# A change to a kernel

A Trainium2 kernel in Tile. Each change is traced through the code before it is run; then its result is given, and at the end why.

## The inputs

The reference program's inputs, by name, type and shape:

~~~text
x: float32 [4, 64, 64, 128]
L0_conv_in_proj_w: float32 [512, 128]
L0_conv_conv_w: float32 [256, 1, 3, 3]
L0_conv_conv_b: float32 [256]
L0_conv_x_proj_weight: float32 [4, 40, 256]
L0_conv_dt_projs_weight: float32 [4, 256, 8]
L0_conv_dt_projs_bias: float32 [4, 256]
L0_conv_A_logs: float32 [1024, 16]
L0_conv_Ds: float32 [1024]
L0_conv_out_norm_w: float32 [256]
L0_conv_out_norm_b: float32 [256]
L0_conv_out_proj_w: float32 [128, 256]
L1_conv_w1: float32 [128, 128, 16, 2]
L1_conv_w2: float32 [128, 128, 16, 2]
L1_conv_ff_w0: float32 [128, 512]
L1_conv_ff_b0: float32 [512]
L1_conv_ff_w1: float32 [512, 128]
L1_conv_ff_b1: float32 [128]
L1_conv_ln_g: float32 [128]
L1_conv_ln_b: float32 [128]
L2_conv_key_w: float32 [1, 16, 16, 9, 2]
L2_conv_key_skip_w: float32 [1, 16]
L2_conv_key_skip_b: float32 [16]
L2_conv_query_w: float32 [1, 16, 16, 9, 2]
L2_conv_query_skip_w: float32 [1, 16]
L2_conv_query_skip_b: float32 [16]
L2_conv_value_w: float32 [1, 16, 16, 9, 2]
L2_conv_value_skip_w: float32 [1, 16]
L2_conv_value_skip_b: float32 [16]
L2_conv_proj_w: float32 [16, 1, 32, 17, 2]
L2_conv_proj_skip_w: float32 [16, 1]
L2_conv_proj_skip_b: float32 [1]
L2_conv_norm1_g: float32 [1]
L2_conv_norm1_b: float32 [1]
L2_conv_attn_norm_g: float32 [1]
L2_conv_attn_norm_b: float32 [1]
L2_conv_norm2_g: float32 [1]
L2_conv_norm2_b: float32 [1]
L2_conv_mixer_w1: float32 [1, 1, 32, 17, 2]
L2_conv_mixer_skip_w1: float32 [1, 1]
L2_conv_mixer_skip_b1: float32 [1]
L2_conv_mixer_norm_g1: float32 [1]
L2_conv_mixer_norm_b1: float32 [1]
L2_conv_mixer_w2: float32 [1, 1, 32, 17, 2]
L2_conv_mixer_skip_w2: float32 [1, 1]
L2_conv_mixer_skip_b2: float32 [1]
L2_conv_mixer_norm_g2: float32 [1]
L2_conv_mixer_norm_b2: float32 [1]
L2_conv_mixer_out_g: float32 [1]
L2_conv_mixer_out_b: float32 [1]
L3_conv_qkv_w: float32 [384, 128]
L3_conv_qkv_b: float32 [384]
L3_conv_rpb: float32 [4, 13, 13]
L3_conv_proj_w: float32 [128, 128]
L3_conv_proj_b: float32 [128]
~~~

## The kernel

This version passes the check below. Parts that the changes do not touch are left out, as marked.

~~~python
import itertools
from contextlib import ExitStack
from copy import copy
import numpy as np
import concourse.bass as bass
import concourse.tile as tile
from concourse import mybir
from concourse.masks import make_identity
F32 = mybir.dt.float32
AF = mybir.ActivationFunctionType
ALU = mybir.AluOpType
AX = mybir.AxisListType
PSUM = bass.MemoryType.PSUM
P = 128
Q = 68
NB = 4
NT = 4096
DM = 128
NJ = NT // P
CH = 512
NCH = NT // CH
K4 = 4
WD = 32 * 129 * 16
NS = 16
DENSE = 6
class Shared:
    def __init__(self, tc, pool, A):
        nc = tc.nc
        self.nc, self.tc = nc, tc
        self.ident = pool.tile([P, P], F32, name="ident")
        make_identity(nc, self.ident)
        self.gmat = pool.tile([P, P], F32, name="gmat")
        nc.sync.dma_start(self.gmat, A["c_gmat"])
        self.eps5 = pool.tile([P, 1], F32, name="eps5")
        nc.vector.memset(self.eps5, 1e-5)
    def rstd(self, pool, var, shape, tag):
        r = pool.tile(shape, F32, name=tag)
        self.nc.scalar.activation(r, var, AF.Sqrt, bias=self.eps5[: shape[0]])
        self.nc.vector.reciprocal(r, r)
        return r
    def group_norm(self, src, psum, small, keep=None, tag="gt"):
        nc = self.nc
        st = small.tile([P, NCH, 6], F32, name="gn_st")
        for c in range(NCH):
            ps = psum.tile([P, CH], F32, name="gn_ps", tag=tag)
            for q in range(4):
                nc.tensor.transpose(ps[:, q * P : (q + 1) * P], src(4 * c + q), self.ident)
            nc.vector.bn_stats(st[:, c, :], ps)
            if keep is not None:
                nc.scalar.copy(keep[:, c * CH : (c + 1) * CH], ps)
        return self.group_scale(st, psum, small, tag)
    def group_scale(self, st, psum, small, tag, rstd=None):
        nc = self.nc
        mv = small.tile([P, 2], F32, name="gn_mv")
        nc.vector.bn_aggr(mv, st)
        g = psum.tile([P, 3], F32, name="gn_g", tag=tag)
        gm, gd, gv = g[:, 0:1], g[:, 1:2], g[:, 2:3]
        nc.tensor.matmul(gm, lhsT=self.gmat, rhs=mv[:, 0:1], start=True, stop=True)
        nc.vector.tensor_tensor(gd, mv[:, 0:1], gm, ALU.subtract)
        d = small.tile([P, 1], F32, name="gn_d")
        nc.vector.scalar_tensor_tensor(d, gd, gd, mv[:, 1:2], ALU.mult, ALU.add)
        nc.tensor.matmul(gv, lhsT=self.gmat, rhs=d, start=True, stop=True)
        s = (rstd or self.rstd)(small, gv, [P, 1], "gn_s")
        o = small.tile([P, 1], F32, name="gn_o")
        nc.vector.scalar_tensor_tensor(o, gm, -1.0, s, ALU.mult, ALU.mult)
        return s, o
def layer0(sh, A, x_in, x_out, scr, ahead):
    tc, nc = sh.tc, sh.nc
    with ExitStack() as ctx:
        pool = lambda name, bufs, **kw: ctx.enter_context(tc.tile_pool(name=name, bufs=bufs, **kw))
        wp = pool("l0w", 1)
        tmp = pool("l0tmp", 2)
        small = pool("l0small", 2)
# ... lines 74 to 97 left out
        def exp_rstd(pool, var, shape, tag):
            r = pool.tile(shape, F32, name=tag)
            nc.scalar.activation(r, var, AF.Ln, bias=sh.eps5[: shape[0]])
            nc.scalar.activation(r, r, AF.Exp, scale=-0.5)
            return r
        w_out = wp.tile([P, 2, P], F32, name="w_out")
        nc.sync.dma_start(w_out, A["out_proj"].rearrange("(s p) o -> p s o", p=P))
        A_neg = wp.tile([P, K4, 2, NS], F32, name="A_neg")
        nc.sync.dma_start(A_neg, A["A_logs"].rearrange("(k s p) n -> p k s n", k=K4, s=2))
        nc.scalar.activation(A_neg, A_neg, AF.Exp)
        nc.vector.tensor_scalar(A_neg, A_neg, -1.0, None, ALU.mult)
        D_sum = wp.tile([P, 2], F32, name="D_sum")
        nc.vector.tensor_reduce(D_sum, Ds.rearrange("p k s -> p s k"), AX.X, ALU.add)
        D_diag = wp.tile([P, 2, P], F32, name="D_diag")
        for s in range(2):
            nc.vector.tensor_scalar(D_diag[:, s, :], sh.ident, D_sum[:, s : s + 1], None, ALU.mult)
        taps = wp.tile([P, 2, 9, P], F32, name="taps")
        nc.sync.dma_start(taps, A["conv_rows"].partition_broadcast(P))
        for s in range(2):
# ... lines 117 to 123 stand in the diff
                    pm = bank("cv")
                dy, dx = divmod(t, 3)
                nc.tensor.matmul(
                    pm,
                    lhsT=taps[:, s, t, :],
                    rhs=xn[:, dy : dy + 8, dx : dx + 64],
# ... lines 130 to 136 stand in the diff
            later("act0", gather or by_columns, xo, scr(f"xw{b % 2}")[s], c, slots=10)
        def gates(b, c, v, bank, later, es=(None, None)):
            for s in range(2):
# ... lines 140 to 146 stand in the diff
            return xn
        def opening(bank, steps):
            pair = lambda name: tmp.tile([P, 2, CH], F32, name=name, tag="t4", bufs=4)
            waiting = {"dve": [], "act": []}
            def soon(place, f, *a, slots=1, **kw):
                if place == "dve" or f in gathers:
                    waiting[place[:3]].append(lambda: f(*a, **kw))
                else:
                    f(*a, **kw)
            now = lambda place, f, *a, slots=1, **kw: f(*a, **kw)
            wide = [None, None]
            def gather(xo, s, c):
                n = 4 if c < 4 else DENSE - 4
                first = c % 4 == 0
                if first:
# ... lines 162 to 165 left out
                if c % 4 == n - 1:
                    nc.sync.dma_start(
                        scr("xw0")[s].rearrange("p (w h) -> p w h", h=64)[:, :, 8 * c - 8 * n + 8 : 8 * c + 8],
                        t.rearrange("p h w -> p w h"),
                    )
            gathers = [lambda xo, dst, c, s=s: gather(xo, s, c) for s in range(2)]
            whole = lambda: tmp.tile([P, 2, CH, 4], F32, name="h", bufs=3).rearrange("p s t n -> p (s t n)")
            x = whole().rearrange("p (j d) -> p j d", d=DM)
            for c in range(NCH):
                nc.sync.dma_start(x[:, 4 * c : 4 * c + 4, :], tiles(x_in(0)[c * CH : (c + 1) * CH, :]))
            zeros = pair("zeros").rearrange("p s t -> p (s t)")[:, : WD // P]
            nc.vector.memset(zeros, 0.0)
            for name in ("W00", "W01", "W10", "W11"):
                for g in range(4):
                    nc.sync.dma_start(scr(name)[g].rearrange("(p f) -> p f", p=P), zeros)
            xt, v = whole(), whole()
            st = small.tile([P, NCH, 6], F32, name="gn_st")
            part = lambda t, c: t[:, c * CH : (c + 1) * CH]
            for c in range(NCH):
                pt = bank("gn_ps")
                for q in range(4):
                    nc.tensor.transpose(pt[:, q * P : (q + 1) * P], x[:, 4 * c + q, :], sh.ident)
                nc.vector.bn_stats(st[:, c, :], pt)
                nc.scalar.copy(part(xt, c), pt)
            s_, o_ = sh.group_scale(st, psm, small, "m", exp_rstd)
            grid = lambda t: t.rearrange("p (h w) -> p h w", w=64)
            xg, vg = grid(xt), grid(v)
            scaled = []
            def scale(c):
                nc.vector.tensor_scalar(part(xt, c), part(xt, c), s_, o_, ALU.mult, ALU.add)
                pv = bank("pv")
                nc.tensor.matmul(pv, lhsT=w_in[:, 1, :], rhs=part(xt, c), start=True, stop=True)
                nc.scalar.copy(part(v, c), pv)
            def padded(c):
                xn = rows()
                r0, r1 = max(8 * c - 1, 0), min(8 * c + 9, 64)
                for edge in ([0] if c == 0 else []) + ([9] if c == NCH - 1 else []):
                    nc.gpsimd.memset(xn[:, edge, :], 0.0)
                nc.gpsimd.tensor_copy(xn[:, r0 - 8 * c + 1 : r1 - 8 * c + 1, 1:65], xg[:, r0:r1])
                return xn
            def depthwise(c):
                both = pair("acc")
                acc = both[:, 0]
                ag = grid(acc)
                nc.vector.tensor_scalar(acc, part(v, c), dw[:, 4:5], None, ALU.mult)
                for t in (0, 1, 2, 3, 5, 6, 7, 8):
# ... lines 212 to 215 left out
                    src = vg[:, a + dy - 1 : z + dy - 1, w0 + dx - 1 : w1 + dx - 1]
                    nc.vector.scalar_tensor_tensor(out, src, dw[:, t : t + 1], out, ALU.mult, ALU.add)
                return both
            for c in range(2):
                scale(c)
            last = None
            for c in range(DENSE + 1):
                if c < DENSE:
                    if c + 2 < NCH:
                        scale(c + 2)
                    xn = padded(c)
                    pm = psy.tile([P, 2, 2 * P], F32, name=f"yT{c % 2}").rearrange("p r d -> p (r d)")
                    acc = depthwise(c)
                if last:
                    grown(0, c - 1, 0, last[0], soon, pair("e")[:, 0], gathers[0])
                    grown(0, c - 1, 1, last[1][:, 0], soon, last[1][:, 1], gathers[1])
# ... lines 232 to 238 stand in the diff
                    for f in waiting[place]:
                        f()
                    waiting[place].clear()
                for f in steps[c : c + 1]:
                    f()
            for c in range(DENSE + 2, NCH):
                nc.vector.tensor_scalar(part(xt, c), part(xt, c), s_, o_, ALU.mult, ALU.add)
            for c in range(DENSE, NCH):
                es = pair("e")
                for _ in gates(0, c, xg[:, 8 * c : 8 * c + 8], bank, now, (es[:, 0], es[:, 1])):
                    pass
            return [padded(c) for c in range(DENSE, NCH)]
# ... lines 251 to 258 stand in the diff
                yield "l"
                t = tmp.tile([P, 4, DM], F32, name="xs", tag="t2", bufs=4)
                nc.sync.dma_start(t, tiles(x_in(b)[c * CH : (c + 1) * CH, :]))
                yield "m"
                pt = bank("gn_ps")
                for q in range(4):
                    nc.tensor.transpose(pt[:, q * P : (q + 1) * P], t[:, q, :], sh.ident)
# ... lines 266 to 301 stand in the diff
            def product():
                nc.vector.scalar_tensor_tensor(e, v, bias, e, ALU.add, ALU.mult)
                nc.sync.dma_start(dst, e)
            later("act0", nc.scalar.activation, e, v, AF.Exp, scale=-1.0, bias=minus)
            (log, a), (exp, b), c = wait
            later(log, nc.scalar.activation, e, e, AF.Ln, bias=1.0, slots=a)
            later(exp, nc.scalar.activation, e, e, AF.Exp, scale=-1.0, slots=b)
            later("dve", product, slots=c)
            return e
        def by_columns(xo, dst, c):
            xw = tmp.tile([P, 64, 8], F32, name="xw", tag="t2", bufs=4)
            nc.scalar.copy(xw.rearrange("p w h -> p h w"), xo.rearrange("p (h w) -> p h w", w=64))
            nc.sync.dma_start(dst.rearrange("p (w h) -> p w h", h=64)[:, :, 8 * c : 8 * c + 8], xw)
        kept = []
        def after(b, st, later, bands):
            for c in bands:
                yield "l"
                rows = slice(c * CH, (c + 1) * CH)
                if kept:
                    y = kept.pop()
                else:
                    y = tmp.tile([P, 4, 2 * P], F32, name="yf", tag="t4", bufs=4)
                    nc.sync.dma_start(y, tiles(scr(f"y2{b % 2}")[rows, :]))
                z = tmp.tile([P, 2, CH], F32, name="zf", tag="t4", bufs=4)
                nc.sync.dma_start(z, scr(f"z{b % 3}")[:, :, rows].rearrange("s p t -> p s t"))
                mv = small.tile([P, 4, 2], F32, name="ln_mv")
                for q in range(4):
                    nc.vector.bn_aggr(mv[:, q, :], st[:, 4 * c + q])
# ... lines 330 to 339 stand in the diff
                    pt = spare("pg")
                    for q in range(4):
                        nc.tensor.transpose(pt[:, q * P : (q + 1) * P], y[:, q, s * P : (s + 1) * P], sh.ident)
                    norm = dict(scale=on_w[:, s : s + 1], bias=on_b[:, s : s + 1])
                    later("act0", nc.scalar.activation, yg[:, s, :], pt, AF.Identity, **norm)
                yield "f"
                xr = tmp.tile([P, 4, DM], F32, name="xr", tag="t2", bufs=4)
                nc.sync.dma_start(xr, tiles(x_in(b)[rows, :]))
                if b < NB - 1:
                    yield "g"
                nc.gpsimd.tensor_tensor(yg, yg, z, ALU.mult)
                yield "m"
                op = spare("op").rearrange("p (q d) -> p q d", q=4)
# ... lines 353 to 357 left out
                later("dve", residual, b, rows, xr, op, slots=2)
        def normed(y, mean, factor):
            nc.vector.scalar_tensor_tensor(y, y, mean, factor.to_broadcast([P, 2 * P]), ALU.subtract, ALU.mult)
        def residual(b, rows, xr, op):
            nc.vector.tensor_tensor(xr, xr, op, ALU.add)
            eng = nc.scalar if b == NB - 1 and rows.start <= CH else nc.sync
            eng.dma_start(tiles(x_out(b)[rows, :]), xr)
        def fetch(b, k, c):
            u = tmp.tile([P, 2, CH], F32, name="u")
            pc = NCH - 1 - c if k >= 2 else c
            nc.sync.dma_start(
                u, scr(f"xw{b % 2}" if k % 2 else f"xr{b % 2}")[:, :, pc * CH : (pc + 1) * CH].rearrange("s p t -> p s t")
            )
            return u, (u[:, :, ::-1] if k >= 2 else u)
        def inputs(k, c, u, par, spare):
            bd, Wd = scr(f"B{(NCH * k + c) % 3}"), scr(f"W{k // 2}{par}")
            delta = tmp.tile([P, 2, CH], F32, name="delta")
            du = tmp.tile([P, 2, CH], F32, name="du")
            bank = {}
            outer = spare if spare is any_bank else free_bank
            def project():
                bank["x"] = outer("xd_ps")[0:48, :]
                for s in range(2):
                    nc.tensor.matmul(bank["x"], lhsT=w_x[:, s, k, :], rhs=u[:, s, :], start=(s == 0), stop=(s == 1))
            def rows():
                nc.scalar.copy(xd[0:24, :], bank["x"][0:24, :])
                nc.sync.dma_start(bd, xd[8:24, :])
            def blocks():
                Ct = tmp.tile([48, 32, 16], F32, name="Ct", bufs=1)[32:48]
                nc.scalar.copy(Ct, bank["x"][32:48, :].rearrange("n (a t) -> n t a", t=32))
# ... lines 388 to 391 left out
            def step(s):
                bank[s] = spare("dp")
                nc.tensor.matmul(bank[s], lhsT=w_dt[:, k, s * P : (s + 1) * P], rhs=xd, start=True, stop=True)
            def grown(s):
                nc.scalar.activation(delta[:, s, :], bank[s], AF.Exp)
            def logged(s):
                nc.scalar.activation(delta[:, s, :], delta[:, s, :], AF.Ln, bias=1.0)
            def limited(s):
                nc.vector.scalar_tensor_tensor(delta[:, s, :], delta[:, s, :], 88.0, bank[s], ALU.min, ALU.max)
            def weigh(s):
                nc.gpsimd.tensor_tensor(du[:, s, :], delta[:, s, :], u[:, s, :], ALU.mult)
            do = dict(x=project, xc=rows, cc=blocks)
            for s in range(2):
                for name, f in dict(d=step, e=grown, l=logged, m=limited, du=weigh).items():
# ... lines 406 to 411 left out
        spare = lambda name: psm.tile([P, CH], F32, name=name, tag="m")
        free_bank = lambda name: psy.tile([P, 2, 2 * P], F32, name=f"yT{int(first_out)}").rearrange("p r d -> p (r d)")
        ring = [0]
        def any_bank(name):
            ring[0] += 1
            return spare(name) if ring[0] % 4 == 0 else psx.tile([P, CH], F32, name=name, tag="x")
        orders = [(0, 1, 3, 2)] + [(1, 3, 0, 2)] * (NB - 1)
        units = [(b, k, c) for b in range(NB) for k in orders[b] for c in range(NCH)]
# ... lines 420 to 438 left out
        def transposed():
            nonlocal copied
            todo, copied = copied, None
            pt = None
            if queue:
# ... lines 444 to 446 left out
                pt = ps.tile([P, 4, 2, P], F32, name="pt")
                for j in range(4):
                    t0 = q * P + j * 32
                    for s in range(2):
                        nc.tensor.transpose(
                            pt[:, j, s, :], G["h"][:, s, t0 : t0 + 32, :].rearrange("p t n -> p (t n)"), sh.ident
# ... lines 453 to 457 left out
            if pt is not None:
                hT = tmp.tile([P, 4, 2 * P], F32, name="hT")
                copied = G, q, hT
                return lambda: nc.scalar.copy(hT, pt.rearrange("p j s d -> p j (s d)"))
            return lambda: None
        def products(G, q, hT):
# ... lines 464 to 493 left out
            if G["g"] == 3 and q % 2:
# ... lines 495 to 500 left out
                if k == 2:
                    for r in range(2):
                        nc.vector.bn_stats(U["st"][:, 4 * U["pc"] + 2 * e + r, 0, :], y[:, 2 * e + r, :])
                if q == 3 and U["last"]:
                    kept.append(y)
                elif q == 3:
                    nc.sync.dma_start(U["dst"](k), y)
        order = {mybir.EngineType.PE, mybir.EngineType.Activation, mybir.EngineType.DVE, mybir.EngineType.Pool}
        sides = []
        taken = 0
        TABLE = {
            (6, "pe"): ("x",),
            (7, "act1"): ("xc", "cc"),
            (7, "pe"): ("d0",),
            (8, "act0"): ("e0",),
            (8, "act2"): ("l0",),
            (9, "dve"): ("m0",),
            (9, "pe"): ("d1",),
            (10, "act0"): ("e1",),
            (10, "act2"): ("l1",),
            (11, "dve"): ("m1",),
            (10, "pool"): ("du0",),
            (12, "pool"): ("du1",),
        }
        SIDE = dict(
# ... lines 526 to 538 stand in the diff
            todo.setdefault((slot + slots, place), []).append(lambda: f(*a, **kw))
        def flush(place, at=None):
            for f in todo.pop((slot if at is None else at, place), ()):
                f()
        def flush_all():
            for at in range(slot, slot + 6):
                for place in ("dve", "act0", "act1", "act2"):
                    flush(place, at)
        with tc.manual_schedule(engines=order):
# ... lines 548 to 560 stand in the diff
                pc = NCH - 1 - c if rev else c
                dst = lambda n, pc=pc, b=b: tiles(scr(f"y2{b % 2}" if n == 2 else f"y{n}")[pc * CH : (pc + 1) * CH, :])
                delta, du = ready
                if c == 0:
                    state = small.tile([P, 2, NS], F32, name="state")
                    nc.gpsimd.memset(state, 0.0)
                unit = dict(last=i == len(units) - 1, k=k, pos=pos, rev=rev, pc=pc, u=u, yT=[None, None], started=set(), st=ln_st, dst=dst)
                Ws = unit["Ws"] = {}
                do = None
                def steps(n, place):
                    if do is not None:
                        for name in TABLE.get((n, place), ()):
                            do[name]()
                if len(units) - 12 <= i < len(units) - 8:
                    load_part(nc, ahead["x"], x_out(0), i - len(units) + 12)
                for n in range(NS):
                    slot = NS * i + n
                    g, q = divmod(n, 4)
                    if q == 0:
# ... lines 580 to 585 left out
                        G = dict(unit=unit, g=g, h=h, q=0)
# ... lines 587 to 590 left out
                    for s in range(2):
                        dA = psx.tile([P, CH], F32, name="dA", tag="x")
                        nc.scalar.activation(dA, delta[:, s, :], AF.Exp, scale=A_neg[:, k, s, n : n + 1])
# ... lines 594 to 598 left out
                    copy = transposed() if slot >= LAG else (lambda: None)
                    copy()
                    steps(n, "act2")
                    flush("act2")
# ... lines 603 to 605 left out
                    if q == 3:
                        queue.append(G)
                        if c < NCH - 1:
                            nc.sync.dma_start(state[:, :, 4 * g : 4 * g + 4], h[:, :, CH - 1, :])
                    if i + 1 < len(units):
                        if n == 1:
                            u_next, v_next = fetch(*units[i + 1])
                            do, ready_next, bd_next, Wd_next = inputs(*units[i + 1][1:], v_next, (i + 1) % 2, spare)
                    steps(n, "pe")
                    steps(n, "pool")
                    if n == 10:
                        y = unit["y"] = tmp.tile([P, 4, 2 * P], F32, name="y", tag="t4", bufs=4)
                        if pos > 0:
                            prior = orders[b][pos - 1]
                            if (k - prior) % 2:
                                src = scr(f"y{prior}").rearrange("(w q r) d -> r w q d", w=64, r=2)
                                for r in range(2):
                                    nc.sync.dma_start(y[64 * r : 64 * r + 64], src[r, :, 4 * pc : 4 * pc + 4, :])
                            else:
# ... lines 625 to 635 stand in the diff
                            d.step()
                    sides = [d for d in sides if d.need]
                if i + 1 < len(units):
                    u, bd, Wd, ready = u_next, bd_next, Wd_next, ready_next
                if i % per == per - 1:
                    slot += 1
                    if b + 1 < NB:
                        for d in sides:
                            d.finish(flush_all)
                    if b + 1 < NB:
                        sides = [Side(after(b, ln_st, later, range(NCH)), 8 * 7, NS * (i + 1) + 8, (28 if b + 2 < NB else 22) * NS)]
                elif b == NB - 1 and i % per == 3 * per // 4:
                    done = [NS * (i + 1 + n) + 8 for n in range(NCH)]
                    sides.append(Side(after(b, ln_st, later, range(NCH - 1, -1, -1)), 8 * 6, done[0], 1, done))
            st = ahead["pool"].tile([P, NCH, 6], F32, name="gn_st")
            counted = iter(range(NCH))
            def count():
                for c in itertools.islice(counted, 1):
                    pt = psx.tile([P, CH], F32, name="gn_ps", tag="x")
                    for q in range(4):
                        nc.tensor.transpose(pt[:, q * P : (q + 1) * P], ahead["x"][:, 4 * c + q, :], sh.ident)
                    nc.vector.bn_stats(st[:, c, :], pt)
            while queue or copied:
                copy = transposed()
                count()
                copy()
            for c in range(NCH):
                count()
            ahead["norm"] = sh.group_scale(st, psx, ahead["pool"], "x", exp_rstd)
# ... lines 665 to 673 stand in the diff
        return self.need == "c" and self.run % 9 > 0
    def due(self, slot):
        wait = self.need == "l" and self.loads and slot < self.loads[0]
        return not wait and slot >= self.free_at and self.done * self.slots <= (slot - self.first) * self.count
    def step(self):
        if self.need == "l" and self.loads:
            self.loads.pop(0)
        self.done += 1
        self.run = self.run + 1 if self.need == "c" else 0
        self.need = next(self.pieces, None)
    def finish(self, flush):
        while self.need:
            flush()
            self.step()
        flush()
def layer1_weights(sh, A, wp, wq):
# ... lines 690 to 702 left out
    w["rows"] = wq.tile([P, 3, P], F32, name="rows1")
    nc.scalar.dma_start(w["rows"], A["l1_rows"].partition_broadcast(P))
# ... lines 705 to 707 left out
def layer1_spectrum(sh, w, pools, x_dram, x, norm, out):
    nc = sh.nc
    big, tmp, small, ps = pools["big"], pools["tmp"], pools["small"], pools["ps"]
    if norm is None:
        st = small.tile([P, NCH, 6], F32, name="gn_st")
        for c in range(NCH):
            pt = ps.tile([P, CH], F32, name="gn_ps", tag="a")
            for q in range(4):
                nc.tensor.transpose(pt[:, q * P : (q + 1) * P], x[:, 4 * c + q, :], sh.ident)
            nc.vector.bn_stats(st[:, c, :], pt)
            yield
        norm = sh.group_scale(st, ps, small, "a")
        yield
    s_, o_ = norm
    o8 = small.tile([P, 1], F32, name="o8")
    nc.vector.tensor_scalar(o8, o_, 8.0, None, ALU.mult)
# ... lines 724 to 726 left out
    for axis in range(2):
# ... lines 728 to 732 left out
        for g in range(NJ // 4):
# ... lines 734 to 736 left out
            nc.scalar.activation(
                U.rearrange("p c m l -> p (c m) l")[:, :, 8 * g : 8 * g + 8],
                pu.rearrange("p (l k) -> p k l", l=8),
                AF.Identity,
                scale=s_,
# ... lines 742 to 744 left out
        if axis == 0:
            out["xa"] = tmp.tile([P, NJ, DM], F32, name="xa")
# ... lines 747 to 759 left out
        for g in range(4):
            pt = ps.tile([P, 4, P], F32, name="pt", tag="a")
            for q in range(4):
                l0 = 4 * (4 * g + q)
                nc.tensor.transpose(pt[:, q, :], G[:, l0 : l0 + 4].rearrange("p l m c -> p (l m c)"), sh.ident)
            GT = tmp.tile([P, 4, P], F32, name="GT1", bufs=2)
            nc.scalar.copy(GT, pt)
# ... lines 767 to 785 left out
def layer1_feed(sh, w, pools, x, hT, x_out, last):
    nc = sh.nc
    big, small, ps = pools["big"], pools["small"], pools["ps"]
    def first(c):
        h1 = big.tile([P, 4, CH], F32, name="h1", bufs=2)
        for f in range(4):
            pf = ps.tile([P, CH], F32, name="pf", tag="a")
            nc.tensor.matmul(pf, lhsT=w["ff0"][:, f, :], rhs=hT[:, c * CH : (c + 1) * CH], start=True, stop=True)
            nc.scalar.activation(h1[:, f, :], pf, AF.Relu, bias=w["b0"][:, f : f + 1])
        return h1
    h1_next = first(0)
    for c in range(NCH):
        h1 = h1_next
        if c + 1 < NCH:
            h1_next = first(c + 1)
        yield
        po = ps.tile([P, 4, DM], F32, name="po", tag="b")
# ... lines 803 to 807 left out
        row = lambda n: w["rows"][:, n, :].unsqueeze(1).to_broadcast([P, 4, DM])
        h2 = big.tile([P, 4, DM], F32, name="h2", bufs=2)
        nc.vector.tensor_tensor(h2, po, row(0), ALU.add)
        st = small.tile([P, 4, 6], F32, name="ln_st")
        mv = small.tile([P, 4, 2], F32, name="ln_mv")
        for q in range(4):
            nc.vector.bn_stats(st[:, q, :], h2[:, q, :])
            nc.vector.bn_aggr(mv[:, q, :], st[:, q, :])
        r = sh.rstd(small, mv[:, :, 1], [P, 4], "ln_r")
        for q in range(4):
            nc.vector.tensor_scalar(
                h2[:, q, :], h2[:, q, :], mv[:, q, 0:1], r[:, q : q + 1], ALU.subtract, ALU.mult
# ... lines 820 to 834 left out
def layer1(sh, A, x_in, x_out, l2w, wt, ahead):
    tc, nc = sh.tc, sh.nc
    with ExitStack() as ctx:
# ... lines 838 to 841 left out
        pools |= {"small": pool("l1small", 2), "ps": pool("l1ps", 4, space=PSUM)}
        hT = pools["tmp"].tile([P, NT], F32, name="hT")
        w = layer1_weights(sh, A, pools["tmp"], pools["big"])
        engines = {mybir.EngineType.SP}
        x, norm, fed = ahead["x"], ahead["norm"], iter(())
        setup = iter(())
        with tc.manual_schedule(engines=engines):
            for b in range(NB + 1):
                out = dict(b=b, hT=hT if b == 0 else None)
                if b < NB:
                    spectrum = layer1_spectrum(sh, w, pools, x_in(b), x, norm, out)
                    pieces = 32 + 9 * (norm is None)
                else:
                    spectrum, pieces = iter(()), 0
                turns = 2 * NCH if b > 0 else 1
                for n in range(turns):
                    next(fed, None)
                    for _ in range(pieces * n // turns, pieces * (n + 1) // turns):
                        next(spectrum)
                        next(setup, None)
                for _ in itertools.chain(spectrum, fed):
# ... lines 863 to 865 left out
                if b == 1:
                    ahead["close"]()
# ... lines 868 to 870 left out
                if b + 1 < NB:
                    x, norm = pools["big"].tile([P, NJ, DM], F32, name="x1", bufs=2), None
                    load_image(nc, x, x_in(b + 1))
            for _ in setup:
                pass
        return w2
def layer2_weights(sh, A, wp, setup, ps, wt, w):
    nc = sh.nc
    def load(name, shape, src, pool=wp, eng=nc.sync):
        w[name] = pool.tile(shape, F32, name=name)
        eng.dma_start(w[name], src)
        return w[name]
    load("an", [P, P], A["c_an2"])
    load("quad", [P, 2, Q], A["c_quad"].rearrange("q c m -> c q m"))
    load("gram", [P, 4, 2, 66], A["c_gram"].rearrange("v q c m -> c v q m"))
    load("sy", [Q, 256], A["c_sy2"])
    load("bd", [P, 2, P], A["c_bd2"].rearrange("q k m -> k q m"))
    load("tok", [P, P], A["c_tok"])
    qc = load("qcol", [Q, 8], A["c_qcol"], setup)
    sc = load("scol", [P, 3, 6], A["c_scol"], setup)
    load("scal", [P, 16], A["l2_scal"].partition_broadcast(P))
    rows = load("rows16", [P, 6, 16], A["l2_rows"].partition_broadcast(P), setup)
    for n in (1, 2):
        load(f"mix{n}", [Q, 32], A[f"mix{n}"])
# ... lines 895 to 978 left out
class Pace:
    def __init__(self, nc):
        self.nc, self.free, self.t, self.first, self.aside = nc, {}, 0.0, None, False
# ... lines 982 to 993 left out
        self.free[name] = end
        if self.aside:
            return
        self.first = self.first or name
# ... lines 998 to 1009 left out
    def in_turn(self, works, together):
        works, active, now = iter(works), [], 0.0
        while True:
# ... lines 1013 to 1021 left out
            done = next(a[2], None)
# ... lines 1023 to 1031 left out
def layer2_image(sh, w, pools, x_in, x_out, scr, wt, parity, beside):
    nc = sh.nc
    big, tmp, small, ps = pools
# ... lines 1035 to 1048 left out
    def token_stats(src, st=None):
# ... lines 1050 to 1055 left out
        pm = held([P, 2, NJ], "in_pm")
# ... lines 1057 to 1071 left out
        nc.scalar.activation(sc, var, AF.Sqrt, bias=sh.eps5)
# ... lines 1073 to 1090 left out
    def dft_y(src, scale=None, then=None):
# ... lines 1092 to 1140 left out
    def at(t, u, g0):
# ... lines 1142 to 1152 left out
    s_, o_ = sh.group_scale(gst, ps, small, "a")
# ... lines 1154 to 1160 left out
    st = own([P, NJ, 6], "in_st")
    def scaled(g):
        if g % 2 == 0:
            return
        n = g // 2
        c = C4[n]
        xc = xg[:, c, :]
        eng = nc.vector if n in (2, 3) else nc.gpsimd
        nc.aside = n not in (2, 3)
        eng.tensor_tensor(xc, xc, so[:, 0:1, :].to_broadcast([P, 8, DM]), ALU.mult)
        eng.tensor_tensor(xc, xc, so[:, 1:2, :].to_broadcast([P, 8, DM]), ALU.add)
        rows = slice(1024 * n, 1024 * n + 1024)
        nc.sync.dma_start(scr_x[rows, :].rearrange("(j p) d -> p j d", p=P), xc)
        nc.aside = False
        if n > 0:
            counted(st, xg, range(8 * n - 8, 8 * n))
# ... lines 1177 to 1238 left out
    for v, r0, r1 in ((1, 0, 8), (2, 8, 9), (0, 9, 16), (3, 16, 17), (0, 17, 24), (1, 24, 32), (None, 0, 0)):
# ... lines 1240 to 1263 left out
    for n, (t1, t2) in enumerate(((0, 1), (1, 0), (2, 3))):
# ... lines 1265 to 1376 left out
    st = own([P, NJ, 6], "in_st")
# ... lines 1378 to 1397 left out
    def spectral(src, mix, beside=()):
# ... lines 1399 to 1415 left out
        st = own([P, NJ, 6], "in_st")
# ... lines 1417 to 1437 left out
    sp, st = yield from spectral(z, w["mix1"], residual())
# ... lines 1439 to 1461 left out
    def grown():
        for n, c in enumerate(C4):
            nc.gpsimd.tensor_scalar(m[:, c, :], m[:, c, :], scal(10), None, ALU.mult)
            yield
    sp, st = yield from spectral(m, w["mix2"], grown())
# ... lines 1467 to 1469 left out
    st = own([P, NJ, 6], "in_st")
# ... lines 1471 to 1481 left out
    for n, c in enumerate(C4):
        rows = slice(1024 * n, 1024 * n + 1024)
# ... lines 1484 to 1493 left out
def layer2(sh, w, wp, x_in, x_out, scr, wt):
    tc, nc = sh.tc, sh.nc
    with ExitStack() as ctx:
# ... lines 1497 to 1506 left out
        tmp, small, big = pool("l2tmp", 1), pool("l2small", 1), pool("l2big", 1)
# ... lines 1508 to 1511 left out
        free = [0, 1]
# ... lines 1513 to 1519 left out
def layer3(sh, A, x_in, out, v_pads):
    tc, nc = sh.tc, sh.nc
    tt = nc.vector.tensor_tensor
    with ExitStack() as ctx:
# ... lines 1524 to 1526 left out
        for name, shape, src in (
            ("qkv", [P, 3 * P], A["qkv_w"]),
            ("qkv_b", [P, 3], A["qkv_b"]),
            ("v_b", [P, P], A["v_b"].partition_broadcast(P)),
            ("rpb", [P, 2, 196], A["rpb"]),
            ("proj", [P, P], A["proj_w"]),
# ... lines 1533 to 1536 left out
        scale = 32**-0.5
# ... lines 1538 to 1549 left out
        big, tmp, small = pool("l3big", 2), pool("l3tmp", 2), pool("l3small", 4)
# ... lines 1551 to 1554 left out
        def front(b):
            ring = itertools.count()
            def bank(name):
                if b == 0 and next(ring) % 3:
                    return psS.tile([P, 2, CH], F32, name="ps3")[:, 0, :]
                return psM.tile([P, CH], F32, name=name, tag="m")
            x = big.tile([P, NJ, DM], F32, name="x3")
            load_image(nc, x, x_in(b))
            xn = big.tile([P, NT], F32, name="xn3")
# ... lines 1564 to 1573 left out
            s_, o_ = sh.group_scale(st, psM, small, "m")
# ... lines 1575 to 1579 left out
            for c in range(NCH):
# ... lines 1581 to 1591 left out
                rows = v_pads[b % 2][3 + 8 * c : 11 + 8 * c, 3:67, :].rearrange("(q r) c d -> r c q d", r=2)
# ... lines 1593 to 1595 left out
            for c in range(NCH):
# ... lines 1597 to 1600 left out
                nc.scalar.activation(
# ... lines 1602 to 1604 left out
                    bias=w["qkv_b"][:, 1:2],
                )
                yield
        def queries(b, by):
# ... lines 1609 to 1613 left out
            nc.scalar.activation(
# ... lines 1615 to 1617 left out
                bias=qb,
                scale=scale,
            )
            V = tmp.tile([98, 8, 2, P], F32, name="V3", bufs=3)
            for bx in range(8):
                for half in range(2):
                    r0 = 8 * by + 7 * half
                    nc.sync.dma_start(V[:, bx, half, :], v_pads[b % 2][r0 : r0 + 7, 8 * bx : 8 * bx + 14, :])
            return q, V
        def transpose(U, e, copy):
            pt = psT.tile([98, 2, 2, P], F32, name="pt3")
            for half in range(2):
                for hp in range(2):
                    nc.tensor.transpose(pt[:, half, hp, :], U["S"][:, e, hp, 98 * half : 98 * half + 98], sh.ident)
            U["PT"][e] = tmp.tile([98, 2, 2, P], F32, name="PT3", bufs=4)
            copy(U["PT"][e], pt)
# ... lines 1634 to 1649 left out
        later = []
        pieces = iter(())
        with tc.manual_schedule(engines=engines):
            for _ in front(0):
                pass
            rows = {0: queries(0, 0)}
            for s in range(NU + 6):
# ... lines 1657 to 1688 left out
                if s < NU:
# ... lines 1690 to 1696 left out
                    mx = small.tile([P, 4], F32, name="mx3")
                    nc.vector.tensor_reduce(mx, S.rearrange("p e h k -> p (e h) k"), AX.X, ALU.max, negate=True)
                    units[s] = dict(S=S, mx=mx, V=V, PT=[None, None])
                for f in later:
                    f()
                later = []
                if s - 5 in units:
# ... lines 1704 to 1719 left out
                    if o2 == 3:
# ... lines 1721 to 1724 left out
                        later.append(lambda a=(ob, oy, OT): project(*a))
                if p == 7 and b + 1 < NB and s < NU:
                    pieces = front(b + 1)
                if b2 == 2 and p < 30 and s < NU:
                    rows[s // 4 + 1] = queries(b, by + 1)
                next(pieces, None)
                if p == 31 and b + 1 < NB:
                    for _ in pieces:
                        pass
                    rows[s // 4 + 1] = queries(b + 1, 0)
                rows.pop(s // 4 - 1, None)
            for f in later:
                f()
def network(tc, A, out):
    nc = tc.nc
    with ExitStack() as ctx:
        const = ctx.enter_context(tc.tile_pool(name="const", bufs=1))
        dram = ctx.enter_context(tc.tile_pool(name="dram", bufs=1, space=bass.MemoryType.DRAM))
        sh = Shared(tc, const, A)
        x1, x2, x3 = ([dram.tile([NT, DM], F32, name=f"x{n}_{b}") for b in range(NB)] for n in (1, 2, 3))
        scr = [dram.tile([NT, DM], F32, name=f"scr{n}") for n in range(4)]
# ... lines 1746 to 1749 left out
        l0 |= {f"B{n}": dram.tile([NS, CH], F32, name=f"l0_B{n}") for n in range(3)}
        early = ExitStack()
        pool = early.enter_context(tc.tile_pool(name="l1x", bufs=1, side="right"))
        ahead = dict(pool=pool, x=pool.tile([P, NJ, DM], F32, name="x1"), close=early.close)
        layer0(sh, A, lambda b: A["x"][b], lambda b: x1[b], l0.__getitem__, ahead)
        l2w = ctx.enter_context(tc.tile_pool(name="l2w", bufs=1, reuse_waits="tile"))
        w2 = layer1(sh, A, lambda b: x1[b], lambda b: x2[b], l2w, wt, ahead)
        layer2(sh, w2, l2w, lambda b: x2[b], lambda b: x3[b], lambda n: scr[n], wt)
        v_pads = [dram.tile([70, 70, DM], F32, name=f"l3_v{n}") for n in range(2)]
        layer3(sh, A, lambda b: x3[b], lambda b: out[b], v_pads)
def constants():
# ... lines 1761 to 1765 left out
    c["c_sy1"] = np.kron(np.eye(4), np.stack([np.cos(a) * al, -np.sin(a) * al], 2).reshape(64, 32).T)
# ... lines 1767 to 1772 left out
    for blk, part in enumerate((0, 1, 1, 0)):
        quad[0, :, blk] = (cs, -sn)[part][:, :17]
        quad[1, :, blk] = (-sn, -cs)[part][:, :17]
    c["c_quad"] = quad.reshape(2, 128, Q)
# ... lines 1777 to 1791 left out
    c["c_sy2"] = sy.reshape(Q, 256)
# ... lines 1793 to 1803 left out
    c["c_qcol"] = qc.reshape(Q, 8)
# ... lines 1805 to 1816 left out
def lay_out(i):
# ... lines 1818 to 1820 left out
    col = lambda v: v.reshape(-1, P).T
    a["l0_cols"] = cat(
        [
# ... lines 1824 to 1827 left out
            i["L0_conv_conv_w"].reshape(2, P, 9)[1],
# ... lines 1829 to 1834 left out
    a["dt_bias"] = i["L0_conv_dt_projs_bias"].reshape(1, K4, 2 * P)
    a["A_logs"] = i["L0_conv_A_logs"]
    a["out_proj"] = i["L0_conv_out_proj_w"].T
    a["conv_rows"] = i["L0_conv_conv_w"].reshape(2, P, 9).transpose(0, 2, 1)
# ... lines 1839 to 1844 left out
    a["l2_scal"] = cat(
        [
            L2[k].reshape(1)
# ... lines 1848 to 1854 left out
    a["l2_rows"] = np.stack(
        [
            L2[k].reshape(-1).repeat(1 if L2[k].size == 16 else 16)
# ... lines 1858 to 1860 left out
    def quad(blocks):
        q = np.zeros((4, 17) + blocks[0].shape[1:], np.float32)
        for n, v in enumerate(blocks):
            q[n, : len(v)] = v
        return q.reshape((Q,) + q.shape[2:])
# ... lines 1866 to 1880 left out
    for n0, key in ((0, "query"), (5, "key")):
        wt = L2[f"{key}_w"][0].transpose(1, 2, 0, 3)
        sw, sb = L2[f"{key}_skip_w"][0], L2[f"{key}_skip_b"]
        for part in range(2):
            qk[:, 0:2, n0 + 2 * part] = wt[:, 1:, :, part].reshape(P, 1, 16)
# ... lines 1886 to 1894 left out
            qk[[0, 64], 2, 10] = sb
        else:
            qk[64, 2, 5:7] = sb
    a["l2_qk"] = qk
    a["qkv_w"] = i["L3_conv_qkv_w"].T
    a["qkv_b"] = col(i["L3_conv_qkv_b"])
    a["v_b"] = i["L3_conv_qkv_b"][2 * P :]
    rpb = np.full((2, 2, 8, 8, 14, 14), -1e30, np.float32)
    for r in range(8):
        for c in range(8):
            rpb[:, :, r, c, r : r + 7, c : c + 7] = i["L3_conv_rpb"].reshape(2, 2, 13, 13)[:, :, 3:10, 3:10]
    a["rpb"] = rpb.transpose(1, 2, 3, 0, 4, 5).reshape(P, 2, 196)
# ... lines 1907 to 1912 stand in the diff
    from concourse.bass_utils import run_bass_kernel_spmd
    nc = bacc.Bacc("TRN2", target_bir_lowering=False, num_devices=1)
    arrays, A = {}, {}
    for name, a in {**constants(), **lay_out({k: np.asarray(v) for k, v in inputs.items()})}.items():
        arrays[f"in_{name}"] = a
        A[name] = nc.dram_tensor(f"in_{name}", a.shape, mybir.dt.from_np(a.dtype), kind="ExternalInput").ap()
    out = nc.dram_tensor("out", (4, NT, DM), F32, kind="ExternalOutput").ap()
    with tile.TileContext(nc) as tc:
        network(tc, A, out)
    r = run_bass_kernel_spmd(nc, [arrays], core_ids=[0])
    return r.results[0]["out"].reshape(4, 64, 64, DM)
~~~

## The check

Each version is built for the chip and then run in the instruction-level simulator with its race detector on. The run must end, and the outputs must be finite and agree with the reference within bounds. A version can fail by a data race, a semaphore race, a deadlock, NaN or inf, wrong values, a read of memory that it has not written, or a refusal by the build. The simulator fills memory that was never written with NaN and refuses most reads of bytes that still belong to an earlier tile. Tile gives a tile its slot at its first write; tiles of one tag take their slots in the order in which the code first writes them, while other ready work may be reordered; a deadlock over slots is found when the kernel is built.

## Change 1, to the kernel above

~~~diff
--- before.py
+++ after.py
@@ -117,7 +117,7 @@
             tap = taps[:, s]
             nc.vector.tensor_tensor(tap, tap, w_in[:, s : s + 1, :].to_broadcast([P, 9, P]), ALU.mult)
         tiles = lambda ap: ap.rearrange("(q p) d -> p q d", p=P)
-        def conv(xn, s, bank):
+        def conv(xn, s, bank, out):
             for t in range(9):
                 yield "c"
                 if t == 0:
@@ -130,7 +130,7 @@
                     start=(t == 0),
                     stop=(t == 8),
                 )
-            return pm
+            out.append(pm)
         def grown(b, c, s, pm, later, e=None, gather=None):
             bias = conv_b[:, s : s + 1], conv_nb[:, s : s + 1]
             xo = silu(pm, *bias, scr(f"xr{b % 2}")[s, :, c * CH : (c + 1) * CH], later, (("act0", 2), ("act0", 3), 4), e)
@@ -140,7 +140,7 @@
                 yield "z"
                 zp = bank("zp")
                 nc.tensor.matmul(zp, lhsT=w_in[:, 2 + s, :], rhs=v, start=True, stop=True)
-                silu(zp, 0.0, 0.0, scr(f"z{b % 3}")[s, :, c * CH : (c + 1) * CH], later, (("act1", 1), ("act2", 1), 2), es[s])
+                silu(zp, 0.0, 0.0, scr(f"z{b % 3}")[s, :, c * CH : (c + 1) * CH], later, (("act0", 2), ("act0", 3), 4), es[s])
         def rows():
             xn = tmp.tile([P, 10, 66], F32, name="xn", bufs=3)
             nc.gpsimd.memset(xn[:, :, 0:66:65], 0.0)
@@ -232,7 +232,7 @@
                 if c < DENSE:
                     for _ in gates(0, c, xg[:, 8 * c : 8 * c + 8], bank, soon):
                         pass
-                    for _ in conv(xn, 0, lambda name: pm):
+                    for _ in conv(xn, 0, lambda name: pm, []):
                         pass
                     last = pm, acc
                 for place in ("dve", "act"):
@@ -251,8 +251,8 @@
         def rest(tiles, bank, later):
             for c, xn in enumerate(tiles, DENSE):
                 for s in range(2):
-                    pm = yield from conv(xn, s, bank)
-                    grown(0, c, s, pm, later)
+                    yield from conv(xn, s, bank, out := [])
+                    grown(0, c, s, out[0], later)
         def before(b, bank, later):
             st = small.tile([P, NCH, 6], F32, name="gn_st")
             for c in range(NCH):
@@ -266,36 +266,28 @@
                 later("dve", lambda c=c, pt=pt: nc.vector.bn_stats(st[:, c, :], pt))
             yield "m"
             s_, o_ = sh.group_scale(st, psm, small, "m", exp_rstd)
-            xn, ahead = None, rows()
-            nc.gpsimd.memset(ahead[:, 0, :], 0.0)
-            for c in range(NCH + 1):
-                behind, xn = xn, ahead
-                if c < NCH:
-                    yield "l"
-                    t = tmp.tile([P, 4, DM], F32, name="xt", tag="t2", bufs=4)
-                    nc.sync.dma_start(t, tiles(x_in(b)[c * CH : (c + 1) * CH, :]))
-                    if c < NCH - 1:
-                        ahead = rows()
-                    else:
-                        nc.gpsimd.memset(xn[:, 9, :], 0.0)
-                    yield "x"
-                    pt = bank("x_ps")
-                    for q in range(4):
-                        nc.tensor.transpose(pt[:, q * P : (q + 1) * P], t[:, q, :], sh.ident)
-                    grid = pt.rearrange("p (h w) -> p h w", w=64)
-                    parts = [(xn[:, 1:9, 1:65], grid)]
-                    if c > 0:
-                        parts.append((behind[:, 9:10, 1:65], grid[:, 0:1]))
-                    if c < NCH - 1:
-                        parts.append((ahead[:, 0:1, 1:65], grid[:, 7:8]))
-                    for dst, src in parts:
-                        later("dve", nc.vector.tensor_scalar, dst, src, s_, o_, ALU.mult, ALU.add)
-                    yield from gates(b, c, xn[:, 1:9, 1:65], bank, later)
-                if c == 0:
-                    continue
+            def load(c):
+                xn = tmp.tile([P, 10, 66], F32, name="xn", bufs=3)
+                nc.sync.dma_start(xn, A["x_t"][b, :, 8 * c : 8 * c + 10, :])
+                return xn
+            def scaled(xn, c, r0, r1):
+                inner = xn[:, max(r0, int(c == 0)) : min(r1, 10 - int(c == NCH - 1)), 1:65]
+                nc.scalar.activation(inner, inner, AF.Identity, scale=s_, bias=o_)
+            yield "l"
+            ahead = load(0)
+            yield "x"
+            later("act2", scaled, ahead, 0, 0, 10)
+            for c in range(NCH):
+                xn = ahead
+                yield from gates(b, c, xn[:, 1:9, 1:65], bank, later)
                 for s in range(2):
-                    pm = yield from conv(behind, s, bank)
-                    grown(b, c - 1, s, pm, later)
+                    for t, piece in enumerate(conv(xn, s, bank, out := [])):
+                        yield piece
+                        if c < NCH - 1 and (s, t) == (0, 0):
+                            ahead = load(c + 1)
+                        if c < NCH - 1 and s == 1 and t == 1:
+                            later("act2", scaled, ahead, c + 1, 0, 10)
+                    grown(b, c, s, out[0], later)
         def silu(v, bias, minus, dst, later, wait, e=None):
             if e is None:
                 e = tmp.tile([P, CH], F32, name="e", tag="t2", bufs=4)
@@ -330,10 +322,10 @@
                 rs = small.tile([P, 4], F32, name="ln_r")
                 later("act1", nc.scalar.activation, rs, mv[:, :, 1], AF.Ln, bias=sh.eps5)
                 yield "n"
-                nb = spare("nb")[:, 0:4]
+                nb = small.tile([P, 4], F32, name="nb")
                 nc.scalar.activation(nb, rs, AF.Exp, scale=-0.5)
                 for q in range(4):
-                    later("dve", normed, y[:, q, :], mv[:, q, 0:1], nb[:, q : q + 1])
+                    later("dve", normed, y[:, q, :], mv[:, q, 0:1], nb[:, q : q + 1], slots=1 + q // 1)
                 yg = tmp.tile([P, 2, CH], F32, name="yg", bufs=2)
                 for s in range(2):
                     yield "m"
@@ -526,13 +518,13 @@
             m={0, 1, 2, 4, 5, 11, 12, 13, 14, 15},
             x={0, 1, 4, 5, 11, 12, 13, 14, 15},
             n={0, 1, 2, 3, 4, 11, 12, 14, 15},
-            z={0, 1, 2, 3, 4, 11, 12, 13, 14, 15},
+            z={13, 1},
             c={11},
             g={7},
             f=(),
             l=(),
         )
-        SPACE = dict(m=1, x=1, n=1, z=2, c=3, g=0)
+        SPACE = dict(m=1, x=1, n=1, z=4, c=3, g=0)
         todo = {}
         slot = 0
         def later(place, f, *a, slots=1, **kw):
@@ -548,13 +540,13 @@
             idle = lambda: None
             left = opening(any_bank, [idle, fetched, idle, begun, grown_steps, readied])
             u, ready, bd, Wd, Bb = (got[n] for n in ("u", "ready", "bd", "Wd", "Bb"))
-            sides.append(Side(rest(left, spare, later), 18 * len(left), 0, 2 * NS * len(left)))
+            sides.append(Side(rest(left, spare, later), 18 * len(left), 0, 2 * NS * len(left), taps=True))
             for i, (b, k, c) in enumerate(units):
                 if i % per == 0:
                     ln_st = small.tile([P, NJ, 1, 6], F32, name="ln_st")
                     first = len(left) if b == 0 else 0
                     if b + 1 < NB:
-                        sides.insert(len(sides) if b == 0 else 0, Side(before(b + 1, spare, later), 17 + 8 * 22, NS * (i + first), (28 - first) * NS))
+                        sides.insert(len(sides) if b == 0 else 0, Side(before(b + 1, spare, later), 19 + 8 * 20, NS * (i + first), (27 - first) * NS, taps=True))
                 first_out = i > 0 and rev
                 rev = k >= 2
                 pos = orders[b].index(k)
@@ -625,11 +617,14 @@
                                 nc.sync.dma_start(y, dst(prior))
                     inside = [d for d in sides if d.inside]
                     free = not inside and slot >= taken
-                    for d in inside or [d for d in sides if free and n in SIDE[d.need] and d.due(slot)][:1]:
+                    for d in inside or [d for d in sides if free and d.need != "n" and n in SIDE[d.need] and d.due(slot)][:1]:
                         taken = slot + SPACE[d.need]
                         d.free_at = slot + 1
                         d.step()
                     for d in sides:
+                        if d.need == "n" and n in SIDE["n"] and d.due(slot) and (inside or not any(o.taps for o in sides)):
+                            d.free_at = slot + 4
+                            d.step()
                         if d.need in ("f", "l") and d.due(slot):
                             if d.need == "l":
                                 d.free_at = slot + 3
@@ -665,9 +660,9 @@
             for d in sides:
                 d.finish(flush_all)
 class Side:
-    def __init__(self, pieces, count, first, slots, loads=()):
+    def __init__(self, pieces, count, first, slots, loads=(), taps=False):
         self.pieces, self.count, self.first, self.slots, self.loads = pieces, count, first, slots, list(loads)
-        self.done, self.run, self.free_at = 0, 0, first
+        self.done, self.run, self.free_at, self.taps = 0, 0, first, taps
         self.need = next(pieces)
     @property
     def inside(self):
@@ -1907,6 +1902,7 @@
     a["proj_w"] = i["L3_conv_proj_w"].T
     a["proj_b"] = i["L3_conv_proj_b"]
     a["x"] = i["x"].reshape(4, NT, DM)
+    a["x_t"] = np.pad(i["x"].reshape(4, 64, 64, DM).transpose(0, 3, 1, 2), ((0, 0), (0, 0), (1, 1), (1, 1)))
     return {k: np.ascontiguousarray(v) for k, v in a.items()}
 def kernel(**inputs):
     import concourse.bacc as bacc
~~~

### Trace

1. The hunks in diff order.
 - `conv` hands `pm` back through a list.
 - `silu` for z uses act0 +1, +2, +3 and dve +4.
 - The `opening` and `rest` callers of `conv` are adapted.
 - `before` drops its second transposing pass. It loads `xn` (tag "xn", 3 buffers) from the new `x_t` and scales it in place on ScalarE through act2.
 - `nb` moves from a PSUM "m" bank to `small`; the `normed` calls are spread over slots +1 to +4.
 - `SIDE["z"]` becomes {13, 1}, and `SPACE["z"]` becomes 4.
 - The Side counts change: 19+8*20 pieces over (27-first)*NS slots, with a `taps` flag.
 - "n" pieces are stepped in the second loop.
 - `lay_out` adds `x_t`.

2. `conv(xn, s, bank, out := [])`: an unparenthesised walrus is legal as a positional argument. `out.append(pm)` runs after matmul t=8, and `grown` reads `out[0]` after the generator ends. This closes.

3. `x_t` has shape (4, 128, 66, 66), and rows `8*c : 8*c + 10` reach 66 at c=7. Scaling covers columns 1:65, rows 1:10 at c=0, 0:10 in the middle and 0:9 at c=7, so the padding stays zero. Each tile holds its own halo rows. The values are right.

4. Is an `xn` tile read before it is scaled? The "x" piece at slot t queues `scaled` for act2 at t+1. `flush("act2")` stands before the side loop, so the z matmul, at t+1 or later, follows it in code order. For c+1, `scaled` is queued after piece (1,1), with seven tap pieces still to come. The load is issued after piece (0,0). All of this is ordered.

5. Operands: ScalarE takes [P,1] scale and bias operands, and an in-place SBUF access is allowed. `nb` in SBUF is legal for VectorE. `rs` is emitted one slot after "l" and "n" waits three slots. The `normed` call for q=3 is queued for +4, and `free_at = slot + 4` holds the next transposing piece until then. The position of `flush("dve")` is in lines left out; the transposes need it ahead of the side loop.

6. PSUM "m" banks: the buffer count is left out. zp is held to +4, and `SPACE` z=4 keeps the next z away until then; the removal of `nb` and `x_ps` lowers demand. Nothing printed shows a cycle. The "t4" tiles yf and zf may wait longer for "n", but a pool allocates from free slots, and two running `y` tiles fit beside them.

7. Does the new pace finish `before(1)` in time? `fetch(*units[i + 1])` runs at n == 1 of unit 31, slot 497, taking the 32 units per image from `units`. There units[32] is (1, 1, 0), so it reads `xw1[:, :, 0:512]`: columns w=0..7 with every h. It therefore needs `by_columns` of all eight bands, for both s, emitted earlier in code order.

8. First trips for b=0. `rest` stands first in `sides`, and its taps start only at n=11 and run nine slots: 11-19, 27-35, 43-51, 59-67. `SPACE["c"]` is 3, so `taken` ends at 70. `before(1)` starts at slot 32 with "l". Its "m" is allowed at n in {0,1,2,4,5,11..15}. Slots 36 and 37 are taken, 43 and 59 go to `rest`, and 52 and 53 are taken again. The first "m" is at slot 75.

9. Each "l" follows its "m" by one slot and sets `free_at` three later. The eight stats "m" pieces land at 75, 79, 84, 91, 95, 100, 107 and 111. The `group_scale` piece is at 112, "l" at 113 and "x" at 116 (n=4). The side is behind its pace (piece d is due at 32 + 2.23d), so `due` never delays it.

10. z is now allowed only at n=13 and n=1: slots 125 and 129. Taps for s=0 run 139-147 and for s=1 155-163. The next z pair is at 173 and 177, with taps from 187. A band costs 48 slots: no z fits between n=3 and n=11, and c starts only at 11.
 - Band 3: z 269 and 273, taps 283-291 and 299-307.
 - Band 7: z 461 and 465, taps 475-483 and 491-499.

11. Does the old code miss the same deadline? There x for band 0 is also at 116, but z at 123 and 125 and then the whole of x, z, z for band 1 (129, 130, 132) fit before the taps at 139. Seven tap pairs at 48-slot spacing end at 451. The last pair follows directly at 459-467 and 475-483. `by_columns` is queued 10 later, at 493, before 497. The count agrees with the passing version, by four slots.

12. New code: `grown(1, 7, 0, ...)` runs at 483, so its `by_columns` is emitted at 493. `grown(1, 7, 1, ...)` runs at 499, so `by_columns` lands at 509. The fetch at 497 has already been issued. No earlier write of s=1, h=56..63 exists in the code at that point, so no RAW dependency makes the DMA wait; the later store is only ordered behind the read. `d.finish(flush_all)` comes after slot 511 and cannot help.

13. What do those bytes hold? `opening` writes "xw0" only, and `before(1)` is the first writer of "xw1". The s=1 entries for h=56..63 are unwritten, so the simulator gives NaN. The fetch reads these bytes for `u`, which feeds the `w_x` matmul, delta and the scan of image 1.

14. Later images: for b=1 the side starts with the image, and no `rest` delays it. "x" falls at relative slot 48, z at 49 and 61, and taps begin at 75. The last pair ends at 435, well before 497. Only the first image is hit.

15. Forecast: the scaling, legality and lifetime checks above give no other definite fault. The missed order at the first image change follows from slot counts fixed at build time, so it holds on every schedule. It would most likely appear as NaN from the unwritten part of xw1; a report as an unwritten read is the nearest alternative.

Verdict before the run: it produces NaN or inf (chance of passing: 14 in 100).

### Result

The version produced NaN or inf.

~~~text
NonfiniteError: l0_xw1_94 has 8192 nan elements, 6.25%
~~~

## Trying a fix

Steps 12 and 13 found it: the 8192 NaN in `l0_xw1_94` are 128 channels by 8 columns by 8 rows, 6.25% of the 131072 elements fetched for `(1, 1, 0)`. Image 1 must read `xw1` after its last store; starting with `k=0` supplies that without disturbing banks or pacing.

~~~diff
--- before.py
+++ after.py
@@ -408,5 +408,5 @@
             ring[0] += 1
             return spare(name) if ring[0] % 4 == 0 else psx.tile([P, CH], F32, name=name, tag="x")
-        orders = [(0, 1, 3, 2)] + [(1, 3, 0, 2)] * (NB - 1)
+        orders = [(0, 1, 3, 2)] * 2 + [(1, 3, 0, 2)] * (NB - 2)
         units = [(b, k, c) for b in range(NB) for k in orders[b] for c in range(NCH)]
         per = len(units) // NB
~~~

At slot 497 unit 32 now reads only band 0 of `xr1`, stored long before. `xw1` is first read at slot 625, after the store at 509 and the finish at 511. Image 0 already runs this direction order, so its accumulation and `W` use are exercised. The risks are a left-out line that ties the order to the image number, and a bank or tile-slot fault that the NaN hid. Chance of passing: 80 in 100.

The patched version passed the check.

The run confirms that image 1 passes once its first 512 entries come from `xr1` (the patched version was not run on a chip). The patch cures the missed order and leaves the piece slots alone. "Without disturbing banks" is too wide: `first_out = i > 0 and rev` makes image 1's `yT` banks follow the order. It gives up one same-parity step: 0-1 and 3-2 switch, before only 3-0. A `SIDE` set that shortens the 48 slots of a band could be tried instead (not run). A faster `Side` pace alone would not help, since `due` never delays this side (step 9).

## Why change 1 failed

Of the writes to the bytes that it reads, a DMA here waits only for those that stand earlier in code order. `later` and the slot counts fix that order when the kernel is built, so a store queued behind the fetch gives the read nothing to wait on.

Nothing but the count protected the lines before: x and z of a band ran ahead of the taps of the band in front of it, so band 7's taps followed band 6's with no z between. Here band 7's two z pieces stand between them. With the old z slots in the new piece order, the taps would fall at the same slots.

A chip would be harmed: by the code, the fetch precedes the store and would take whatever DRAM held (not run).

The trace in hindsight. The forecast was right. Steps 10 to 12 decided it, and recounting gives the same slots, including the old store in step 11 and the 435 for the later images in step 14. Step 5 left the place of `flush("dve")` open and step 6 the bank count. The patched version keeps the changed side pieces and passed, so neither brought a fault that the check sees there. Step 7 took 32 units per image from `units`; the definition of `per`, printed only beside the patch, agrees. No second fault showed.

To carry over. When a hand-scheduled kernel's pieces are reordered or its slot sets changed, recount the slot of the last deferred store against the slot that issues the first load of those bytes: a load emitted earlier in code does not wait for that store.
